# A change to a kernel

A Trainium2 kernel in raw Bass. Each change is traced through the code before it is run; then its result is given, and at the end why.

## The inputs

From the reference program:

~~~python
kernel_name = 'mk_adaln_d1_jaxref_r4_e501ff'
_drawn_inputs = setup_inputs
def setup_inputs(seed: int=0):
    np.random.seed(seed)
    _w = jnp.asarray
    def _L0_attn_setup():
        import jax, jax.numpy as jnp
        import numpy as np
        N_HEAD = 16
        key = jax.random.key(seed)
        k1, k2, k3 = jax.random.split(key, 3)
        B, T, C = (4, 512, 512)
        x = jax.random.normal(k1, (B, T, C), dtype=jnp.float32)
        W_attn = jax.random.normal(k2, (3 * C, C), dtype=jnp.float32) * 0.02
        W_proj = jax.random.normal(k3, (C, C), dtype=jnp.float32) * 0.02
        return {'x': x, 'W_attn': W_attn, 'W_proj': W_proj}
    _L0_attn_in = _L0_attn_setup()
    def _L0_ffn_setup():
        import jax, jax.numpy as jnp
        import numpy as np
        B, P = (32, 64)
        DIMS = [512, 1024, 1024, 512]
        key = jax.random.key(seed)
        ks = jax.random.split(key, 7)
        def lin(k, fan_out, fan_in):
            s = 1.0 / np.sqrt(fan_in)
            return jax.random.uniform(k, (fan_out, fan_in), jnp.float32, -s, s)
        return {'classifier_input': jax.random.normal(ks[0], (B, P, DIMS[0]), jnp.float32), 'W1': lin(ks[1], DIMS[1], DIMS[0]), 'b1': jax.random.uniform(ks[2], (DIMS[1],), jnp.float32, -0.02, 0.02), 'W2': lin(ks[3], DIMS[2], DIMS[1]), 'b2': jax.random.uniform(ks[4], (DIMS[2],), jnp.float32, -0.02, 0.02), 'W3': lin(ks[5], DIMS[3], DIMS[2]), 'b3': jax.random.uniform(ks[6], (DIMS[3],), jnp.float32, -0.02, 0.02)}
    _L0_ffn_in = _L0_ffn_setup()
    _L0_c = _w((lambda *s: np.random.randn(*s).astype(np.float32) * 0.05)(8, 512))
    _L0_wmod = _w((lambda *s: np.random.randn(*s).astype(np.float32) * 0.05)(512, 6 * 512) * 512 ** (-0.5))
    _d = {'L0_attn_x': _L0_attn_in['x'], 'L0_attn_W_attn': _L0_attn_in['W_attn'], 'L0_attn_W_proj': _L0_attn_in['W_proj'], 'L0_ffn_W1': _L0_ffn_in['W1'], 'L0_ffn_b1': _L0_ffn_in['b1'], 'L0_ffn_W2': _L0_ffn_in['W2'], 'L0_ffn_b2': _L0_ffn_in['b2'], 'L0_ffn_W3': _L0_ffn_in['W3'], 'L0_ffn_b3': _L0_ffn_in['b3'], 'L0_c': _L0_c, 'L0_wmod': _L0_wmod}
    _x0 = _d['L0_attn_x']
    _d['L0_attn_x'] = jax.random.normal(jax.random.fold_in(jax.random.key(seed), 1), (8, 512, 512), dtype=_x0.dtype)
    del _x0
    return _d
def setup_inputs(seed=0):
    import zlib
    import numpy as np
    out = dict(_drawn_inputs(seed))
    spreads = {}
    factors = {'L0_attn_W_attn': 8.0,
     'L0_attn_W_proj': 8.0,
     'L0_ffn_W1': 10.56,
     'L0_ffn_b1': 64.0,
     'L0_ffn_b2': 64.0,
     'L0_ffn_b3': 63.723,
     'L0_ffn_W2': 2.973}
    for name, (base, spread) in spreads.items():
        noise = np.random.default_rng([zlib.crc32(name.encode()), seed]).standard_normal(out[name].shape)
        drawn = base * np.exp(spread * noise) if base else spread * noise
        out[name] = jnp.asarray(drawn.astype(out[name].dtype))
    for name, factor in factors.items():
        out[name] = (out[name] * factor).astype(out[name].dtype)
    return out
~~~

## The kernel

This version passes the check below. Parts that the changes do not touch are left out, as marked.

~~~python
from contextlib import ExitStack
import concourse.bass as bass
from concourse import mybir
F32 = mybir.dt.float32
F32R = mybir.dt.float32r
F16 = mybir.dt.float16
BF16 = mybir.dt.bfloat16
ALU = mybir.AluOpType
ACT = mybir.ActivationFunctionType
AX = mybir.AxisListType
P = 128
B, T, C = 8, 512, 512
H, D = 16, 32
F = 1024
NC_ = C // P
# ... lines 16 to 27 left out
def f32(ap):
    return ap.bitcast(F32)
def wait_apart(engine, sem, value, held):
    engine.wait_ge(*held)
    engine.wait_ge(sem, value)
class Memory:
# ... lines 34 to 39 left out
    def sem(self, name):
        return self.ctx.enter_context(self.nc.semaphore(name))
# ... lines 42 to 44 left out
        mem = Memory(nc, ctx)
# ... lines 46 to 71 left out
TURN, QK, V = "turn", "qk", "v"
def qk(f):
    return [(QK, f, c) for c in range(NC_)]
# ... lines 75 to 77 left out
SEQUENCE = [(TURN, c) for c in range(NC_)] + qk(0) + qk(1) + qk(2) + qk(3) + values(0, 0) + values(0, 1) \
    + values(0, 2) + qk(4) + values(0, 3) + qk(5) + qk(6) + qk(7) \
# ... lines 80 to 92 left out
CARRIED = [[item for item, at in zip(SEQUENCE[sum(PER_SLOT):], CARRIED_AT) if at == u] for u in range(UNITS)]
assert sum(PER_SLOT) + len(CARRIED_AT) == len(SEQUENCE)
def last_item(item):
    return item[0] == TURN or item[-1] == (NC_ - 1 if item[0] == QK else 1)
# ... lines 97 to 102 left out
def unit_of(item):
    return item if item[0] == TURN else item[:-1]
# ... lines 105 to 107 left out
def layer_program(nc, mem, x, wqkv_t, c_t, wmod, ident, mod_cols, attn_dram, gate_dram, y_dram, y2_dram, x2_dram,
# ... lines 109 to 140 left out
            gmem = Memory(nc, gate_ctx)
            sign = gmem.sb("gate_sign", [B, 2, C])
            gates = gmem.sb("gates", [B, 2, C])
        stack.append(amem.sb("stack3", [P, 2, 4, T], F32R))
        v = amem.sb("v_parts", [P, NT, H, VW], BF16)
        with ExitStack() as rows_ctx:
            mod_rows = Memory(nc, rows_ctx).sb("mod_rows", [B, 2, 2, C])
        prob = amem.sb("prob", [P, UNITS, 512])
        with ExitStack() as wm_ctx:
            wm = Memory(nc, wm_ctx).sb("wmod_sb", [P, 2, NC_, C])
        prob_hi = amem.sb("prob_hi", [P, 2, UNITS, 512], F16)
        prob_lo = amem.sb("prob_lo", [P, 2, UNITS, 512], F16)
        o_sum = amem.sb("o_sum", [P, 2, NT, 2, D])
        o_rcp = amem.sb("o_rcp", [P, 2, NT, 2, 1])
        o = amem.sb("o_rows", [P, 2, NT, P])
        score_bank, key_bank, lin_bank = amem.banks("score", 2), amem.banks("key_score", 2), amem.banks("lin", 2)
        o_bank, turn_bank = amem.banks("o_bank", 1)[0], amem.banks("turn", 1)[0]
    c_in, gates_out = mem.sem("c_in"), mem.sem("gates_out")
    raw_in = [mem.sem(f"raw_in{k}") for k in range(len(W_ORDER))]
    wm_in = [mem.sem(f"wm_in{j}") for j in range(2)]
    pool_step, exp_done, silu_step, mod_mm, mod_row, mod_turned, mod_taken, gate_row, gate_step, w_hi, w_lo = (
        mem.sem(n) for n in ("pool_step", "exp_done", "silu_step", "mod_mm", "mod_row", "mod_turned", "mod_taken",
                             "gate_row", "gate_step", "w_hi", "w_lo"))
    wm_gate_in = mem.sem("wm_gate_in")
# ... lines 165 to 171 stand in the diff
    score_done, score_taken, max_hi, turn_done, turn_taken = (
        mem.sem(n) for n in ("score_done", "score_taken", "max_hi", "turn_done", "turn_taken"))
    max_in = [mem.sem(f"max_in{p}") for p in range(PAIRS)]
    key_done, prob_ready, lo_dve, lo_pool, pv_done, o_taken, o_scaled, consts, ones_ready = (
        mem.sem(n) for n in ("key_done", "prob_ready", "lo_dve", "lo_pool", "pv_done", "o_taken", "o_scaled",
                             "consts", "ones_ready"))
    o_out = [mem.sem(f"o_out{g}") for g in range(2)]
    LIN_CREDITS, SCORE_CREDITS, KEY_CREDITS, PV_CREDITS, SCALED_CREDITS, V_CREDITS = 2, 2, 2, 4, 2, 2
    O_CREDITS = 1
    STACK_DMAS = 3 * 4
    MOD_STEPS, GATE_STEPS = 2, 8
    WARM_UP = 16
    V_UNITS = 2 * NT
    def lin_no(n, unit):
        return LIN * n + ORDER.index(unit)
    def w_block(tile, k):
        return tile[:, :, W_ORDER[k]:W_ORDER[k] + W_BLOCK]
    def w_part(part, k):
        first = W_ORDER[k]
        if first < 2 * C:
            return wqk[:, part, :, first:first + W_BLOCK]
        return wv[:, part, :, first - 2 * C:first - 2 * C + W_BLOCK]
    def w_ready(f):
        at = (f % 2) * C + f // 2 * P
        return 1 + max(k for k, first in enumerate(W_ORDER) if first <= at < first + W_BLOCK)
    def load_mod(engine, i):
        column, half = MOD_LOADS[i]
        dst, arrived = (wm[:, half], wm_in[half]) if i < 4 else (wm_gate[:], wm_gate_in)
# ... lines 200 to 203 left out
    def turn_bank_of(n, c):
        return score_bank[c - 2] if n == 0 and c >= 2 else lin_bank_of((TURN, c))
    def full_of(n, c):
        return o[:, c - 2].rearrange("p t n -> p (t n)") if n == 0 and c >= 2 else full[:, c % 2, :]
# ... lines 208 to 241 left out
    class Released:
        def query_key_weights(self, engine):
            engine.wait_ge(lin_done, lin_no(B - 1, (QK, 2 * GROUPS - 1)) + 1)
        def unit_reached(self, engine, p, u):
            if p < PAIRS:
                engine.wait_ge(score_done, unit_no(B - 1, p, u) + 1)
            elif p < PAIRS + 2:
                engine.wait_ge(key_done, unit_no(B - 1, p - 2, u) + 1)
        def projections(self, engine):
            engine.wait_ge(lin_done, LIN * B)
        def projections_taken(self, engine):
            engine.wait_ge(lin_taken, LIN_CREDITS + LIN * B)
# ... lines 254 to 258 left out
        def key_scores(self, engine, pair):
            engine.wait_ge(key_done, unit_no(B - 1, pair, UNITS))
# ... lines 261 to 282 left out
    with nc.Block() as block:
        @block.sync
        def _(sp):
            def load_x(n):
                for t in range(NT):
                    sp.dma_start(xt[:, t, :], x[n, t * P:(t + 1) * P, :]).then_inc(x_in[t], 16)
            def load_stack(n, g):
                sp.wait_ge(lin_taken, LIN_CREDITS + lin_no(n, (QK, 2 * g + 1)) + 1)
                if n == 0 and g == 0:
                    sp.sem_inc(stack_in[0], 16 * STACK_DMAS)
                    for j in range(4):
                        for block_row in range(3):
                            load_rows(g, block_row, j, first_stack_in[j])
                    return
                if n == 0 and g == 3:
                    sp.wait_ge(gates_out, 16)
                for block_row in range(3):
                    for j in range(4):
                        load_rows(g, block_row, j, stack_in[g])
            def load_rows(g, block_row, j, arrived):
                q_part, k_part = ((0, 0), (1, 0), (0, 1))[block_row]
                src = f32(qk_parts[32 * j:32 * j + 32, g % 2, :, :, :]).rearrange("p s l n -> p (s l) n")
                step = 2 + k_part - q_part
                sp.dma_start(f32(stack[g][32 * block_row:32 * block_row + 32, :, j, :]),
                             src[:, q_part:q_part + step + 1:step, :]).then_inc(arrived, 16)
            def after_item(n, item):
                if item[0] == QK and item[1] % 2 and last_item(item):
                    load_stack(n, item[1] // 2)
# ... lines 311 to 316 stand in the diff
            for half in range(2):
                sp.wait_ge(mod_mm, half + 1)
                load_mod(sp, 2 + half)
            load_mod(sp, 4)
            for item in before_first():
                after_item(0, item)
            def slot(b, p, first, more):
                if first and p == 0:
                    wait_apart(sp, lin_done, lin_no(b, (TURN, NC_ - 1)) + 1, (o_out[0], 16))
                    load_x(b + 1)
                if p == NEXT_FROM + 1 and b + 2 < B:
                    wait_apart(sp, lin_done, lin_no(b + 1, (TURN, NC_ - 1)) + 1, (o_out[0], 16))
                    load_x(b + 2)
                for u in range(UNITS):
                    if first and (p, u) == (3, 0):
                        sp.wait_ge(gate_step, GATE_STEPS)
                        sp.dma_start(gate_dram.rearrange("b (g n) -> b g n", g=2), gates[:]).then_inc(gates_out, 16)
                    for n, item in work(b, p, u, more):
                        after_item(n, item)
                    done = behind(b, p, 4, first)
                    if u == 1 and done and done[1] % 2:
                        g = done[1] // 2
                        wait_apart(sp, o_scaled, SCALED_CREDITS + PAIRS * done[0] + done[1] + 1, (o_out[0], 16))
                        cols = slice(g * P, (g + 1) * P)
                        sp.dma_start(attn_dram[done[0], :, cols].rearrange("(t p) n -> p t n", p=P),
# ... lines 342 to 353 left out
        def _(pool):
            nc.gpsimd.memset(minus_half[:], -0.5).then_inc(consts, 1)
            nc.gpsimd.memset(ident[:], 0.0).then_inc(pool_step, 1)
            nc.gpsimd.memset(ident_bf[:], 0.0).then_inc(pool_step, 1)
            nc.gpsimd.memset(mask_qk[:], 0.0).then_inc(pool_step, 1)
            nc.gpsimd.memset(mask_kq[:], 0.0).then_inc(pool_step, 1)
            pool.wait_ge(consts, 1)
            pool.wait_ge(pool_step, 4)
            for m in (ident, ident_bf):
                nc.gpsimd.affine_select(out=m[:], in_=m[:], compare_op=ALU.not_equal, fill=1.0, base=0,
                                        pattern=[[-1, P]], channel_multiplier=1).then_inc(pool_step, 1)
            nc.gpsimd.affine_select(out=mask_qk[:], in_=mask_qk[:], compare_op=ALU.is_ge, fill=MASKED, base=0,
                                    pattern=[[-1, P]], channel_multiplier=1).then_inc(pool_step, 1)
            nc.gpsimd.affine_select(out=mask_kq[:], in_=mask_kq[:], compare_op=ALU.is_ge, fill=MASKED, base=0,
                                    pattern=[[1, P]], channel_multiplier=-1).then_inc(pool_step, 1)
            pool.sem_inc(lo_pool, len(LO_ON_POOL))
            pool.sem_inc(o_scaled, SCALED_CREDITS)
            def ones(g):
                pool.wait_ge(ones_ready, g + 1)
                nc.gpsimd.memset(f32(stack[g][3 * D:3 * D + 2, 1, :, :]), 1.0).then_inc(ones_ready, 1)
            def inverse_deviation(n):
                pool.wait_ge(var_ready, n + 1)
                nc.gpsimd.tensor_tensor(rstd[:], var_eps[:], minus_half[:], ALU.pow).then_inc(rstd_ready, 1)
            nc.gpsimd.memset(v[:, :, :, 3 * D:VW], 1.0).then_inc(ones_ready, 1)
            ones(0)
            pool.wait_ge(ones_ready, 2)
            inverse_deviation(0)
# ... lines 381 to 386 stand in the diff
                if item[0] != V or not last_item(item):
                    return
                g, t = item[1:3]
                hs = slice(g * H // 2, (g + 1) * H // 2)
                rest = full[:, ORDER.index((V, g, t)) % 2, 0:C // 2].rearrange("p (h d) -> p h d", d=D)
                pool.wait_ge(v_mid_ready, v_no(n, g, t) + 1)
                nc.gpsimd.tensor_tensor(v[:, t, hs, 0:D], rest, v[:, t, hs, 2 * D:3 * D], ALU.subtract)\
# ... lines 394 to 399 stand in the diff
            pool.wait_ge(ones_ready, 3)
            def values_until(p):
                return V_CREDITS + sum(item[0] == V and last_item(item)
                                       for item in before_first() + [i for q in range(p) for s in WORK[q] for i in s])
            def slot(b, p, first, more):
                if first and p == 1:
                    pool.wait_ge(w_lo, len(W_ORDER))
                    pool.wait_ge(v_split, values_until(1))
                    ones(2)
                    pool.wait_ge(ones_ready, 4)
                if first and p == 4:
                    pool.wait_ge(mod_mm, 6)
                    pool.wait_ge(gates_out, 16)
                    pool.wait_ge(v_split, values_until(4))
                    pool.wait_ge(lo_pool, 3 * len(LO_ON_POOL))
                    ones(3)
                    pool.wait_ge(ones_ready, 1 + GROUPS)
                for u in range(UNITS):
                    key = behind(b, p, 2, first)
                    if key and u in LO_ON_POOL:
                        pool.wait_ge(prob_ready, KEY_CREDITS + unit_no(*key, u) + 1)
                        nc.gpsimd.tensor_tensor(prob_lo[:, key[1] % 2, u, :], prob[:, u, :],
                                                prob_hi[:, key[1] % 2, u, :], ALU.subtract).then_inc(lo_pool, 1)
                    done = behind(b, p, 4, first)
# ... lines 424 to 443 left out
        def _(act):
# ... lines 445 to 447 left out
            act.sem_inc(prob_ready, KEY_CREDITS)
            act.sem_inc(turn_taken, 1)
            act.sem_inc(max_in[PAIRS - 1], 32)
            def modulate(n, c):
                if c == 0:
                    act.wait_ge(mod_ready, n + 1)
                if c < 2:
                    act.wait_ge(v_split, V_CREDITS - 1 + c + V_UNITS * n)
                elif n:
                    act.wait_ge(h_low, NC_ * n + c - 1)
                nc.scalar.activation(full_of(n, c), turn_bank_of(n, c)[:], ACT.Identity,
                                     scale=mod_now[:, NC_ + c:NC_ + c + 1], bias=mod_now[:, c:c + 1])\
                    .then_inc(lin_act, 1)
            def qk_hi(f):
                nc.scalar.copy(qk_parts[:, f // 2 % 2, f % 2, 0, :], lin_bank_of((QK, f))[:]).then_inc(lin_act, 1)
            def v_high_parts(n, g, t):
# ... lines 464 to 466 left out
                nc.scalar.copy(v[:, t, hs, D:2 * D], heads(lin_bank_of((V, g, t))[:, 0:C // 2])).then_inc(lin_act, 1)
                act.wait_ge(lin_taken, LIN_CREDITS + lin_no(n, (V, g, t)) + 1)
                nc.scalar.copy(v[:, t, hs, 2 * D:3 * D], heads(full[:, ORDER.index((V, g, t)) % 2, 0:C // 2]))\
                    .then_inc(v_mid_ready, 1)
            def after_item(n, item, very_first=False):
# ... lines 472 to 474 left out
                if item[0] == QK and item[1] % 2 == 0 and not (very_first and item[1] < 4):
                    g = item[1] // 2
                    act.wait_ge(stack_in[(g - 2) % GROUPS], 16 * STACK_DMAS * (n + 1 if g >= 2 else n))
                    if n == 0 and g == 2:
                        for j in range(4):
                            act.wait_ge(first_stack_in[j], 16 * 3)
                act.wait_ge(lin_done, lin_no(n, unit) + 1)
                if item[0] == TURN:
                    modulate(n, item[1])
                elif item[0] == QK:
                    qk_hi(item[1])
                else:
                    v_high_parts(n, item[1], item[2])
            def weights_high(k):
                act.wait_ge(raw_in[k], 16)
                nc.scalar.copy(w_part(0, k), w_block(raw, k)).then_inc(w_hi, 1)
            act.wait_ge(c_in, 16)
            nc.scalar.activation(silu[:], cc[:], ACT.Exp, scale=-1.0).then_inc(exp_done, 1)
            def take_row(s, j):
                act.wait_ge(mod_mm, 2 * s + j + 1)
                nc.scalar.copy(mod_rows[:, s, j], key_bank[j][0:B, :]).then_inc(mod_row, 1)
            def take_gate(g):
                act.wait_ge(mod_mm, 4 + g + 1)
                act.wait_ge(w_lo, len(W_ORDER))
# ... lines 499 to 509 stand in the diff
                    for k in range(3, len(W_ORDER)):
                        weights_high(k)
            def slot(b, p, first, more):
                if first and p == 2:
                    act.wait_ge(mod_turned, 2)
                for u in range(UNITS):
                    if first and p == 0 and u in (2, 4):
                        take_row(1, u // 2 - 1)
                    if first and (p, u) == (1, 2):
                        take_gate(0)
                        load_mod(act, 5)
                    if first and (p, u) == (2, 3):
                        take_gate(1)
                    key = behind(b, p, 2, first)
                    if key:
                        n, q = key
                        bank = key_bank[(UNITS * q + u) % 2]
                        act.wait_ge(key_done, unit_no(n, q, u) + 1)
                        if u == 0:
                            act.wait_ge(pv_done, PV_CREDITS + H * n + 2 * (q - 2) + 2)
                        nc.scalar.activation(prob_hi[:, q % 2, u, :], bank[:], ACT.Exp, scale=SOFTMAX_SCALE,
                                             bias=P_SHIFT)
                        if u in LO_ON_DVE:
                            act.wait_ge(lo_dve, len(LO_ON_DVE) * (PAIRS * n + q) + LO_ON_DVE.index(u) + 1)
# ... lines 534 to 551 left out
        def _(dve):
            dve.sem_inc(lin_taken, LIN_CREDITS)
            dve.sem_inc(v_split, V_CREDITS)
            dve.sem_inc(score_taken, SCORE_CREDITS)
            dve.sem_inc(lo_dve, len(LO_ON_DVE))
            dve.sem_inc(o_taken, O_CREDITS)
# ... lines 558 to 567 left out
            def take_mod(n):
                nc.vector.tensor_copy(mod_now[:], mod_cols[:, 0, :, n]).then_inc(mod_ready, 1)
            def normalise(n, tiles):
                dve.wait_ge(rstd_ready, n + 1)
                for t in tiles:
                    nc.vector.tensor_scalar(xt[:, t, :], xt[:, t, :], mean_var[:, t, 0:1], rstd[:, t:t + 1],
                                            ALU.subtract, ALU.mult).then_inc(x_norm, 1)
            def h_high(n, c):
                nc.vector.tensor_scalar(h[:, 0, c, :], turn_bank_of(n, c)[:], mod_now[:, NC_ + c:NC_ + c + 1],
                                        mod_now[:, c:c + 1], ALU.mult, ALU.add).then_inc(lin_taken, 1)
            def qk_lo(f):
                nc.vector.tensor_tensor(qk_parts[:, f // 2 % 2, f % 2, 1, :], lin_bank_of((QK, f))[:],
                                        f32(qk_parts[:, f // 2 % 2, f % 2, 0, :]), ALU.subtract).then_inc(lin_taken, 1)
            def heads(ap):
                return ap.rearrange("p (h d) -> p h d", d=D)
            def v_rest(n, g, t):
                hs = slice(g * H // 2, (g + 1) * H // 2)
                before = v_before(g, t)
                if before:
                    dve.wait_ge(v_split, V_CREDITS + V_UNITS * n + before)
                rest = heads(full[:, ORDER.index((V, g, t)) % 2, 0:C // 2])
                nc.vector.tensor_tensor(rest, heads(lin_bank_of((V, g, t))[:, 0:C // 2]), v[:, t, hs, D:2 * D],
                                        ALU.subtract).then_inc(lin_taken, 1)
            def after_item(n, item):
# ... lines 592 to 598 stand in the diff
                if item[0] == QK:
# ... lines 600 to 605 stand in the diff
                                        ALU.subtract).then_inc(w_lo, 1)
            def take_columns(s):
                dve.wait_ge(mod_turned, s + 1)
                at = s * 2 * NC_ * B
                made = o_bank[:, at:at + 2 * NC_ * B].rearrange("p (j b) -> p j b", b=B)
                nc.vector.tensor_copy(mod_cols[:, s, 0:NC_, :], made[:, 0:NC_]).then_inc(mod_taken, 1)
                nc.vector.tensor_scalar_add(mod_cols[:, s, NC_:2 * NC_, :], made[:, NC_:2 * NC_], 1.0)\
                    .then_inc(mod_taken, 1)
            def gate_part(g, i):
                made = 4 * g
                if i == 0:
                    dve.wait_ge(gate_row, g + 1)
                    nc.vector.tensor_scalar(sign[:, g], gates[:, g], 0.0, 0.5, ALU.is_ge, ALU.subtract)\
                        .then_inc(gate_step, 1)
                elif i == 1:
                    dve.wait_ge(gate_step, made + 1)
                    nc.vector.tensor_tensor(gates[:, g], gates[:, g], sign[:, g], ALU.mult).then_inc(gate_step, 1)
                elif i == 2:
                    dve.wait_ge(gate_step, made + 2)
                    nc.vector.tensor_scalar(gates[:, g], gates[:, g], GATE_FLOOR / 2, 4.0, ALU.max, ALU.mult)\
                        .then_inc(gate_step, 1)
                else:
                    dve.wait_ge(gate_step, made + 3)
                    nc.vector.tensor_tensor(gates[:, g], gates[:, g], sign[:, g], ALU.mult).then_inc(gate_step, 1)
            dve.wait_ge(exp_done, 1)
            nc.vector.tensor_scalar_add(silu[:], silu[:], 1.0).then_inc(silu_step, 1)
            dve.wait_ge(silu_step, 1)
            nc.vector.reciprocal(silu[:], silu[:]).then_inc(silu_step, 1)
            dve.wait_ge(silu_step, 2)
            nc.vector.tensor_tensor(silu[:], silu[:], cc[:], ALU.mult).then_inc(silu_step, 1)
# ... lines 636 to 649 stand in the diff
            def gather_output(n, q, hh):
                dve.wait_ge(pv_done, PV_CREDITS + H * n + 2 * q + hh + 1)
                if hh == 0:
                    dve.wait_ge(o_scaled, PAIRS * n + q + 1)
                parts = o_bank[:, 0:NT * VW].rearrange("p (t w) -> p t w", t=NT)
                nc.vector.tensor_reduce(o_sum[:, q % 2, :, hh, :],
                                        parts[:, :, 0:3 * D].rearrange("p t (k d) -> p t d k", k=3),
                                        axis=AX.X, op=ALU.add)
                nc.vector.reciprocal(o_rcp[:, q % 2, :, hh, :], parts[:, :, 3 * D:VW]).then_inc(o_taken, 1)
            def slot(b, p, first, more):
                for u in range(UNITS):
                    if first and p == 0 and u in (1, 3):
                        weights_low(4 + u // 2)
                    if first and (p, u) == (2, 0):
                        take_columns(1)
                    if first and p in (2, 3) and u:
                        gate_part(p - 2, u - 1)
                    turned = behind(b, p, 1, first)
                    if u == 2 and turned:
                        n, q = turned
                        dve.wait_ge(turn_done, PAIRS * n + q + 1)
                        dve.wait_ge(max_in[(q - 1) % PAIRS], 32 * (n + 1 if q else n))
                        nc.vector.tensor_scalar_mul(max_rows[:, 0, :], turn_bank[0:2 * NT, 0:P], -1.0)\
                            .then_inc(max_hi, 1)
                        dve.wait_ge(max_hi, PAIRS * n + q + 1)
                        nc.vector.scalar_tensor_tensor(
                            out=max_rows[:, 1, :], in0=turn_bank[0:2 * NT, 0:P], scalar=-1.0,
                            in1=f32(max_rows[:, 0, :]), op0=ALU.mult, op1=ALU.subtract).then_inc(turn_taken, 1)
# ... lines 678 to 692 left out
                    if key and u in LO_ON_DVE:
                        dve.wait_ge(prob_ready, KEY_CREDITS + unit_no(*key, u) + 1)
                        nc.vector.tensor_tensor(prob_lo[:, key[1] % 2, u, :], prob[:, u, :],
                                                prob_hi[:, key[1] % 2, u, :], ALU.subtract).then_inc(lo_dve, 1)
                    for n, item in work(b, p, u, more):
                        after_item(n, item)
                    stats_of = row_step(STATS_AT, SECOND_STATS_AT, b, p, u)
                    if stats_of:
                        n, t = stats_of
                        row_stats(n, (t,))
                        if t == NT - 1:
                            variance(n)
                            take_mod(n)
                    rows_of = row_step(NORM_AT, SECOND_NORM_AT, b, p, u)
                    if rows_of:
                        n, t = rows_of
                        normalise(n, (t,))
                    if not more:
                        early(p, u)
            early, mlp_rest = mlp_dve(dve)
            over_batches(dve, slot)
            mlp_rest()
        @block.tensor
        def _(pe):
            def turn(n, c):
                if c == 0:
                    pe.wait_ge(x_norm, NT * (n + 1))
                bank = turn_bank_of(n, c)
                for t in range(NT):
# ... lines 722 to 729 stand in the diff
                for k, (wl, hl) in enumerate(TERMS):
                    mm = nc.tensor.matmul(lin_bank_of((QK, f))[:], wqk[:, wl, c, at:at + P], h[:, hl, c, :],
                                          start=(c == 0 and k == 0), stop=(c == NC_ - 1 and k == 2))
                return mm
            def v_terms(n, g, t, i):
                at = g * C // 2
                if isinstance(n, int) and n == 0 and i == 0:
                    pe.wait_ge(w_lo, 1 + W_ORDER.index(2 * C + at))
                for c in (2 * i, 2 * i + 1):
                    for k, (wl, hl) in enumerate(TERMS):
                        mm = nc.tensor.matmul(lin_bank_of((V, g, t))[:, 0:C // 2], h[:, hl, c, t * P:(t + 1) * P],
                                              wv[:, wl, c, at:at + C // 2],
                                              start=(c == 0 and k == 0), stop=(c == NC_ - 1 and k == 2))
                return mm
# ... lines 744 to 749 stand in the diff
                    mm = turn(n, item[1])
                elif item[0] == QK:
                    mm = qk_terms(n, item[1], item[2])
                else:
                    mm = v_terms(n, *item[1:])
                if last_item(item):
                    mm.then_inc(lin_done, 1)
            def warm_up():
                for _ in range(WARM_UP):
                    nc.tensor.matmul(score_bank[0][:], ident_bf[:], ident_bf[:].unsqueeze(1).broadcast_to([P, NT, P]),
                                     start=True, stop=True)
            def condition_row(bank, weights):
                for c in range(NC_):
                    mm = nc.tensor.matmul(bank[0:B, :], silu[:, c, :], weights[:, c, :],
                                          start=(c == 0), stop=(c == NC_ - 1))
                mm.then_inc(mod_mm, 1)
            def mod_row_of(s, j):
                pe.wait_ge(wm_in[j], 16 * (s + 1))
                if s:
                    pe.wait_ge(mod_row, j + 1)
                condition_row(key_bank[j], wm[:, j])
            def mod_columns(s):
                for j in (SHIFT, SCALE):
                    pe.wait_ge(mod_row, 2 * s + j + 1)
                    for block in range(NC_):
                        at = ((s * 2 + j) * NC_ + block) * B
                        mm = nc.tensor.transpose(o_bank[:, at:at + B], mod_rows[:, s, j, block * P:(block + 1) * P],
                                                 ident[0:B, 0:B])
                mm.then_inc(mod_turned, 1)
            def gate_row_of(g):
                pe.wait_ge(wm_gate_in, 16 * (g + 1))
                if g == 0:
                    pe.wait_ge(mod_row, 3)
                else:
                    pe.wait_ge(mod_taken, 2 * MOD_STEPS)
                condition_row((key_bank[0], o_bank)[g], wm_gate)
            pe.sem_inc(pv_done, PV_CREDITS)
            pe.wait_ge(pool_step, 8)
            warm_up()
            pe.wait_ge(silu_step, 3)
# ... lines 790 to 796 stand in the diff
                    mod_columns(0)
            def masks(b, p, u, key):
                if p < PAIRS:
                    bank = score_bank[(UNITS * p + u) % 2]
                    pe.wait_ge(score_taken, unit_no(b, p, u) + 1)
                    nc.tensor.matmul(diagonals(bank, u, False), ident_bf[:], mask_for(mask_qk, u),
                                     start=True, stop=False, skip_group_check=True)
                if key:
                    bank = key_bank[(UNITS * key[1] + u) % 2]
                    pe.wait_ge(prob_ready, unit_no(*key, u) + 1)
                    nc.tensor.matmul(diagonals(bank, u, True), ident_bf[:], mask_for(mask_kq, u),
                                     start=True, stop=False, skip_group_check=True)
            def scores_by_query(b, p, u):
                bank = score_bank[(UNITS * p + u) % 2]
                if u == 0:
                    pe.wait_ge(stack_in[p // 2], 16 * STACK_DMAS * (b + 1))
                if b == 0 and p < 2 and u in (0, 2):
                    pe.wait_ge(first_stack_in[2 * p + u // 2], 16 * 3)
                for _, hh, t, col in (r for r in BY_QUERY if r[0] == u):
                    head, n = 2 * p + hh, P * (t + 1)
                    rows = stack[head // 4][0:3 * D, :, head % 4, :]
                    mm = nc.tensor.matmul(bank[:, col:col + n], rows[:, 0, t * P:(t + 1) * P], rows[:, 1, 0:n],
                                          start=False, stop=True,
                                          skip_group_check=True)
                mm.then_inc(score_done, 1)
# ... lines 822 to 947 left out
def mlp(nc, mem, x, attn_dram, gate_dram, y_dram, y2_dram, x2_dram, wproj_t, w1_t, w2_t, w3_t, b1_c, b2_c, b3, ident,
        mod_cols, out, stats, mean_var, var_eps, rstd, minus_half, b1_cols, b2_cols, shift, released):
    middle_ctx, contract_ctx = ExitStack(), ExitStack()
    with middle_ctx:
        mmem = Memory(nc, middle_ctx)
        w2_pairs = {s: twins(mmem, f"w2_{s}", [P, 2, 4, 512]) for s in (1, 5, 2, 0, 4, 3, 6)}
        w2_whole, w2 = ({s: pair[i] for s, pair in w2_pairs.items()} for i in range(2))
# ... lines 955 to 961 left out
    with contract_ctx:
# ... lines 963 to 969 left out
        w3_whole, w3 = ({s: pair[i] for s, pair in w3_pairs.items()} for i in range(2))
# ... lines 971 to 977 left out
    w1_whole, w1 = zip(*(twins(mem, f"w1_{s}", [P, 2, 2, 512]) for s in range(STEPS)))
# ... lines 979 to 992 left out
    ring_whole, ring = zip(*(twins(mem, f"op{i}", [P, 2, 4, HB]) for i in range(3)))
# ... lines 994 to 997 left out
    late_whole, late = zip(first_op, second_op, third_op, fourth_op, fifth_op, sixth_op, seventh_op)
# ... lines 999 to 1002 left out
    const_in, gb_in = mem.sem("const_in"), mem.sem("gb_in")
    at_in = mem.sem("at_in")
    proj_in = [mem.sem(f"proj_in{i}") for i in range(2)]
    w1_in = [mem.sem(f"w1_in{i}") for i in range(4)]
    w2_in = [mem.sem(f"w2_in{i}") for i in range(5)]
    w3_in = [mem.sem(f"w3_in{i}") for i in range(4)]
    ga_in = [mem.sem(f"ga_in{i}") for i in range(2)]
    x_in = [mem.sem(f"res_in{i}") for i in range(2)]
    x2_out = [mem.sem(f"x2_out{i}") for i in range(2)]
    blk_in = [mem.sem(f"blk_in{i}") for i in range(4)]
    y_out = [mem.sem(f"y_out{i}") for i in range(4)]
    y2_out = [mem.sem(f"y2_out{i}") for i in range(STEPS)]
    late_in = [mem.sem(f"late_in{i}") for i in range(STEPS)]
    xs_in, xs_out = mem.sem("xs_in"), mem.sem("xs_out")
    x2_in = [mem.sem(f"x2_in{i}") for i in range(2)]
    gate_in = [mem.sem(f"gate_in{i}") for i in range(2)]
    out_done = [mem.sem(f"out_done{i}") for i in range(2)]
    (w_sum, w_hi, w_ready, att_hi, att_lo, proj_taken, x2_ready, aggr_done, var_ready, rstd_ready, x_norm, rows_act,
     gb_b3_ready, xs_ready, minus_mean, aux_done, op_hi, op_ready, op_sum, prod_done, p1_done, post_done, relu_done, g_done,
     add_done, y_sum, consts) = (mem.sem(n) for n in (
# ... lines 1023 to 1069 left out
    def sync_side(sp):
# ... lines 1071 to 1095 left out
        def load_block(n, i):
# ... lines 1097 to 1103 left out
            elif i >= 2:
# ... lines 1105 to 1118 left out
        def load_late(n, s):
# ... lines 1120 to 1122 left out
            elif s in (0, 5):
                sp.wait_ge(op_sum, sum_no(n - 1, 3) + 1)
                sp.wait_ge(op_ready, op_no(n - 1, {0: 0, 5: 6}[s]) + 1)
            elif s == 6:
# ... lines 1127 to 1336 left out
    def act_side(act):
# ... lines 1338 to 1360 left out
        def hi(n, s):
# ... lines 1362 to 1365 left out
            elif s in RAW_OPS:
# ... lines 1367 to 1370 left out
            elif s in TEMP_OPS:
# ... lines 1372 to 1378 left out
        def first_product(n):
            for half in halves(n):
# ... lines 1381 to 1383 left out
                elif half == 0 and n > B:
                    act.wait_ge(y2_out[5], 16 * min(n - B, B))
                    act.wait_ge(y_sum, 4 * min(n - B, B) - 2)
                elif half == 0 and n:
                    act.wait_ge(y_out[C22], 16 * n)
                nc.scalar.copy(part(p1, n, half), bank_of(n, 0, half)[:]).then_inc(p1_done, 1)
        def relu(n, i):
            bias = (b1_cols, b2_cols)[layer(n)]
            for m in range(4):
                here = made[i][:, m // 2, m % 2 * HB:m % 2 * HB + HB]
                src = here
                if i == C11:
# ... lines 1396 to 1400 left out
                    elif m == 0 and n:
                        act.wait_ge(y_out[C11], 16 * n)
                    src = acc["a"][m // 2][:, m % 2 * HB:m % 2 * HB + HB]
                elif m % 2 == 0:
# ... lines 1405 to 1419 left out
        def w2_hi(s):
            for half in range(2):
# ... lines 1422 to 1427 left out
                elif s == 0:
                    act.wait_ge(w_sum, SUMS_W1 + 4)
                elif s == 1:
                    act.wait_ge(w_sum, SUMS_W2)
                elif s == 2:
                    act.wait_ge(w_ready, W_NO[(MIDDLE, 4, 1)] + 1)
                elif s == 3:
                    act.wait_ge(w2_in[4], 16)
                elif s == 6:
                    act.wait_ge(prod_done, done_no(B - 1, 5, 1) + 1)
                    src = w2_whole[5][:, 0, c]
                elif s == 5:
# ... lines 1440 to 1564 left out
    def dve_side(dve):
        def turned_lo(k, c):
            dve.wait_ge(att_hi, NC_ * k + c + 1)
            nc.vector.tensor_tensor(turned[:, 1, c, :], aux_bank[AUX_NO[(TURNED, k, c)] % 2][:],
                                    f32(turned[:, 0, c, :]), ALU.subtract).then_inc(att_lo, 1)
# ... lines 1570 to 1597 left out
        def first_op_sum(n):
# ... lines 1599 to 1602 left out
            nc.vector.tensor_tensor(temp_view(n, 0), block(n, 1), block(n, 0), ALU.subtract).then_inc(op_sum, 1)
        def second_op_sum(n):
# ... lines 1605 to 1607 left out
            nc.vector.tensor_tensor(op_whole(n, 1), block(n, 3), temp_view(n, 0), ALU.subtract).then_inc(op_sum, 1)
        def sixth_op_sum(n):
# ... lines 1610 to 1613 left out
            nc.vector.tensor_tensor(temp_view(n, 1), op_whole(n, 1), block(n, 2), ALU.subtract).then_inc(op_sum, 1)
        def third_op_sum(n):
            ring_wait(dve, n, 2)
            nc.vector.tensor_tensor(op_whole(n, 2), block(n, 3), block(n, 1), ALU.subtract).then_inc(op_sum, 1)
        def late_sums(n, which):
            k = n - B
            if which == 0:
# ... lines 1621 to 1623 left out
                nc.vector.tensor_tensor(s3[:], c11[:], u2[:], ALU.subtract).then_inc(y_sum, 1)
                dve.wait_ge(y_sum, 4 * k + 1)
                nc.vector.tensor_tensor(u2[:], u2[:], p1[:], ALU.add).then_inc(y_sum, 1)
            else:
# ... lines 1628 to 1630 left out
                nc.vector.tensor_tensor(s2[:], u2[:], c11[:], ALU.subtract).then_inc(y_sum, 1)
# ... lines 1632 to 1634 left out
                nc.vector.tensor_tensor(s4[:], u3[:], s2[:], ALU.subtract).then_inc(y_sum, 1)
# ... lines 1636 to 1644 left out
        def lo(n, s):
            whole_value = op_whole(n, s)
            if layer(n) < CONTRACT:
                if s in RAW_OPS:
                    whole_value = block(n, RAW_OPS[s])
                elif s in TEMP_OPS:
                    whole_value = temp_view(n, TEMP_OPS[s])
            dve.wait_ge(op_hi, op_no(n, s) + 1)
            nc.vector.tensor_tensor(op(n, s)[:, 1], whole_value, f32(op(n, s)[:, 0]), ALU.subtract)\
                .then_inc(op_ready, 1)
        def buffer_free(n, i):
            if n >= CONTRACT * B + 2:
                dve.wait_ge(add_done, 4 * (n - 2 - CONTRACT * B) + RELU_ORDER.index(i) + 1)
            elif n > B:
# ... lines 1659 to 1665 left out
            elif n:
# ... lines 1667 to 1689 left out
        def make_c21(n):
            for half in halves(n):
                dve.wait_ge(prod_done, done_no(n, 5, half) + 1)
                dve.wait_ge(post_done, post_no(n, Y22, half) + 1)
                nc.vector.tensor_tensor(part(u3, n, half), part(u3, n, half), bank_of(n, 5, half)[:], ALU.subtract)\
# ... lines 1695 to 1700 left out
        def proj_lo(half):
            c = 2 * half
            dve.wait_ge(w_hi, W_NO[("proj", half)] + 1)
            nc.vector.tensor_tensor(wproj[:, 1, c:c + 2], wproj_whole[:, 1, c:c + 2], f32(wproj[:, 0, c:c + 2]),
                                    ALU.subtract).then_inc(w_ready, 1)
        def w1_lo(s):
            dve.wait_ge(w_hi, W_NO[(EXPAND, s)] + 1)
            nc.vector.tensor_tensor(w1[s][:, 1], w1_whole[s][:, 1], f32(w1[s][:, 0]), ALU.subtract)\
                .then_inc(w_ready, 1)
        def w1_sum(step):
            a11, a12, a22, a21 = w1_whole[0][:, 1], w1_whole[2][:, 0], w1_whole[5][:, 1], w1_whole[3][:, 1]
            if step == 0:
# ... lines 1713 to 1715 left out
                nc.vector.tensor_tensor(w1_whole[2][:, 1], a11, a12, ALU.subtract).then_inc(w_sum, 1)
            elif step == 1:
# ... lines 1718 to 1720 left out
            elif step == 2:
                dve.wait_ge(w_sum, 2)
                nc.vector.tensor_tensor(w1_whole[1][:, 1], w1_whole[4][:, 1], a11, ALU.subtract).then_inc(w_sum, 1)
            else:
# ... lines 1725 to 1727 left out
                nc.vector.tensor_tensor(w1_whole[6][:, 1], a21, w1_whole[1][:, 1], ALU.subtract).then_inc(w_sum, 1)
        def w2_sum(step, parts=(0, 1)):
# ... lines 1730 to 1740 left out
            elif step == 1:
                dve.wait_ge(w2_in[0], 16)
                dve.wait_ge(w_sum, SUMS_W1 + 2)
                for c in (0, 2):
                    nc.vector.tensor_tensor(s2w[:, c:c + 2], s1[:, c:c + 2], a11[:, c:c + 2], ALU.subtract)\
                        .then_inc(w_sum, 1)
            elif step == 2:
                dve.wait_ge(x2_out[(B - 1) % 2], 16 * (B // 2))
                dve.wait_ge(x_norm, NT * B)
                for c in [2 * half for half in parts]:
                    nc.vector.tensor_tensor(s3w[:, c:c + 2], a11[:, c:c + 2], a21[:, c:c + 2], ALU.subtract)\
                        .then_inc(w_sum, 1)
            else:
# ... lines 1754 to 1756 left out
                for c in [2 * half for half in parts]:
                    nc.vector.tensor_tensor(s4w[:, c:c + 2], a12[:, c:c + 2], s2w[:, c:c + 2], ALU.subtract)\
                        .then_inc(w_sum, 1)
        def w3_sum(step):
# ... lines 1761 to 1763 left out
            if step == 0:
# ... lines 1765 to 1767 left out
                nc.vector.tensor_tensor(t1, w3_raw, b11, ALU.subtract).then_inc(w_sum, 1)
                dve.wait_ge(w3_in[3], 16)
                nc.vector.tensor_tensor(t3, b22, w3_raw, ALU.subtract).then_inc(w_sum, 1)
                dve.wait_ge(w_sum, SUMS_W2 + 1)
                nc.vector.tensor_tensor(t2, b22, t1, ALU.subtract).then_inc(w_sum, 1)
            else:
# ... lines 1774 to 1776 left out
                nc.vector.tensor_tensor(t4, t2, b21, ALU.subtract).then_inc(w_sum, 1)
        def w2_lo(s, parts=(0, 1)):
            for half in parts:
# ... lines 1780 to 1782 left out
                nc.vector.tensor_tensor(w2[s][:, 1, c], value, f32(w2[s][:, 0, c]), ALU.subtract)\
                    .then_inc(w_ready, 1)
        def w3_lo(s):
            dve.wait_ge(w_hi, W_NO[(CONTRACT, s)] + 1)
            nc.vector.tensor_tensor(w3[s][:, 1], w3_whole[s][:, 1], f32(w3[s][:, 0]), ALU.subtract)\
# ... lines 1788 to 2025 left out
    def pe_side(pe):
# ... lines 2027 to 2069 left out
        def sum_free(n, s, half):
            if s == 0 and n:
                if layer(n) < CONTRACT:
                    pe.wait_ge(relu_done, relu_no(n - 1, C11, 2 * half + 1) + 1)
                elif n < CONTRACT * B + 2:
# ... lines 2075 to 2077 left out
            if s in (1, 2) and n:
# ... lines 2079 to 2081 left out
                elif n < CONTRACT * B + 2:
# ... lines 2083 to 2172 left out
~~~

## The check

Each version is built for the chip and then run in the instruction-level simulator with its race detector on. The run must end, and the outputs must be finite and agree with the reference within bounds. A version can fail by a data race, a semaphore race, a deadlock, NaN or inf, wrong values, a read of memory that it has not written, or a refusal by the build. The simulator fills memory that was never written with NaN and refuses most reads of bytes that still belong to an earlier tile.

## Change 1, to the kernel above

~~~diff
--- before.py
+++ after.py
@@ -165,7 +165,8 @@
     x_in = [mem.sem(f"x_in{t}") for t in range(NT)]
     aggr_done, var_ready, rstd_ready, x_norm, mod_ready = (
         mem.sem(n) for n in ("aggr_done", "var_ready", "rstd_ready", "x_norm", "mod_ready"))
-    lin_done, lin_act, lin_taken, h_low = (mem.sem(n) for n in ("lin_done", "lin_act", "lin_taken", "h_low"))
+    lin_done, lin_act, lin_taken, h_low, first_low = (
+        mem.sem(n) for n in ("lin_done", "lin_act", "lin_taken", "h_low", "first_low"))
     v_mid_ready, v_split = (mem.sem(n) for n in ("v_mid_ready", "v_split"))
     stack_in = [mem.sem(f"stack_in{g}") for g in range(GROUPS)]
     first_stack_in = [mem.sem(f"first_stack_in{j}") for j in range(4)]
@@ -311,6 +312,7 @@
             for g in range(2):
                 sp.sem_inc(o_out[g], 16)
             load_x(0)
+            sp.wait_ge(wm_in[1], 16)
             for k, first in enumerate(W_ORDER):
                 sp.dma_start(w_block(raw, k), wqkv_t.rearrange("(c p) n -> p c n", p=P)[:, :, first:first + W_BLOCK])\
                     .then_inc(raw_in[k], 16)
@@ -381,6 +383,10 @@
             def low_part(n, item):
                 if item[0] == TURN:
                     c = item[1]
+                    if n == 0 and c % 2:
+                        return
+                    if n == 0:
+                        pool.wait_ge(lin_act, lin_no(n, item) + 1)
                     pool.wait_ge(lin_taken, LIN_CREDITS + lin_no(n, item) + 1)
                     nc.gpsimd.tensor_tensor(h[:, 1, c, :], full_of(n, c), f32(h[:, 0, c, :]), ALU.subtract)\
                         .then_inc(h_low, 1)
@@ -394,6 +400,9 @@
                     .then_inc(v_split, 1)
             for item in before_first():
                 low_part(0, item)
+            pool.wait_ge(h_low, NC_ // 2)
+            pool.wait_ge(first_low, NC_ // 2)
+            pool.sem_inc(h_low, NC_ // 2)
             pool.wait_ge(h_low, NC_)
             pool.wait_ge(v_split, V_CREDITS + sum(item[0] == V and last_item(item) for item in before_first()))
             ones(1)
@@ -499,11 +508,9 @@
                 nc.scalar.copy(gates[:, g], (key_bank[0], o_bank)[g][0:B, :]).then_inc(gate_row, 1)
             for j in range(2):
                 take_row(0, j)
-            weights_high(0)
+                weights_high(j)
             for item in before_first():
                 after_item(0, item, very_first=True)
-                if item == (TURN, 1):
-                    weights_high(1)
                 if item == (TURN, NC_ - 1):
                     weights_high(2)
                 if item == (QK, 1, NC_ - 1):
@@ -592,7 +599,11 @@
                 if not last_item(item):
                     return
                 if item[0] == TURN:
-                    dve.wait_ge(lin_act, lin_no(n, item) + 1)
+                    if n:
+                        dve.wait_ge(lin_act, lin_no(n, item) + 1)
+                    else:
+                        dve.wait_ge(mod_ready, 1)
+                        dve.wait_ge(lin_done, lin_no(n, item) + 1)
                     h_high(n, item[1])
                     return
                 dve.wait_ge(lin_act, lin_no(n, unit_of(item)) + 1)
@@ -600,6 +611,11 @@
                     qk_lo(item[1])
                 else:
                     v_rest(n, item[1], item[2])
+            def first_low_part(c):
+                dve.wait_ge(lin_act, lin_no(0, (TURN, c)) + 1)
+                dve.wait_ge(lin_taken, LIN_CREDITS + lin_no(0, (TURN, c)) + 1)
+                nc.vector.tensor_tensor(h[:, 1, c, :], full_of(0, c), f32(h[:, 0, c, :]), ALU.subtract)\
+                    .then_inc(first_low, 1)
             def weights_low(k):
                 dve.wait_ge(w_hi, k + 1)
                 nc.vector.tensor_tensor(w_part(1, k), w_block(raw, k), f32(w_part(0, k)),
@@ -636,14 +652,16 @@
             row_stats(0, range(NT))
             variance(0)
             normalise(0, range(NT))
+            weights_low(0)
             take_columns(0)
             dve.wait_ge(mod_taken, 2)
             take_mod(0)
-            weights_low(0)
             for item in before_first():
                 after_item(0, item)
                 if item == (TURN, 1):
                     weights_low(1)
+                if item[0] == TURN and item[1] % 2:
+                    first_low_part(item[1])
                 if item == (QK, 1, NC_ - 1):
                     weights_low(2)
             weights_low(3)
@@ -722,8 +740,10 @@
                     mm = nc.tensor.transpose(bank[:, t * P:(t + 1) * P], xt[:, t, c * P:(c + 1) * P], ident[:])
                 return mm
             def qk_terms(n, f, c):
-                if f == 0:
+                if f == 0 and n:
                     pe.wait_ge(h_low, NC_ * n + c + 1)
+                elif f == 0:
+                    pe.wait_ge((h_low, first_low)[c % 2], c // 2 + 1)
                 if isinstance(n, int) and n == 0 and c == 0:
                     pe.wait_ge(w_lo, w_ready(f))
                 at = (f % 2) * C + (f // 2) * P
@@ -744,6 +764,7 @@
             def do_item(n, item):
                 if n == 0 and item in (qk(0)[0], qk(1)[0]):
                     pe.wait_ge(lin_taken, LIN_CREDITS + item[1] + 1)
+                    pe.wait_ge(lin_act, item[1] + 1)
                 elif (item[0] == TURN or item[-1] == 0) and not (n == 0 and item[0] == TURN):
                     pe.wait_ge(lin_taken, lin_no(n, unit_of(item)) + 1)
                 if item[0] == TURN:
@@ -790,7 +811,7 @@
             for j in (SHIFT, SCALE):
                 mod_row_of(0, j)
             first_items = before_first()
-            first_items[NC_:3 * NC_] = [item for pair in zip(qk(0), qk(1)) for item in pair]
+            first_items[NC_:3 * NC_] = [(QK, f, c) for half in ((0,), (1,), (2, 3)) for f in (0, 1) for c in half]
             for item in first_items:
                 do_item(0, item)
                 if item == (TURN, 1):
~~~

### Trace

1. The diff, hunk by hunk.
   - A semaphore `first_low` is added.
   - SP waits `wm_in[1] >= 16` between `load_x(0)` and the weight-block loads.
   - Pool `low_part`: for n=0 it skips odd TURN columns, and even ones gain a `lin_act` wait.
   - Pool after `before_first()`: waits on `h_low` 2 and `first_low` 2, then `sem_inc(h_low, 2)`.
   - ACT: `weights_high(0)` and `weights_high(1)` now each follow a `take_row`.
   - DVE `after_item`: for n=0 a TURN waits `mod_ready` and `lin_done`, no longer `lin_act`.
   - DVE: new `first_low_part(c)` for c=1,3; `weights_low(0)` moves ahead of `take_columns(0)`.
   - PE `qk_terms`: for n=0, f=0 it waits alternately on `h_low` and `first_low`.
   - PE `do_item`: an added `lin_act` wait for the first items of QK 0 and QK 1.
   - PE: the first eight QK items are reordered.

2. SP wait. Could SP block its own producer? The printed SP code issues loads 2, 3 and 4 (`load_mod(sp, 2 + half)`, `load_mod(sp, 4)`), and ACT issues load 5. Loads 0 and 1 are issued in lines left out. They are not on SP before this point, since the printed SP body runs from `sem_inc(o_out[g], 16)` through `load_x(0)`. PE already needed `wm_in[1] >= 16` for its second row before SP could pass `mod_mm` 2, so the producer does not depend on that later SP work. The next increment of `wm_in[1]`, load 3, is issued by SP itself after the wait, so 16 has one meaning.

3. Start-up cycle check.
   - PE does condition row 0 (`mod_mm` 1) and row 1 (`mod_mm` 2), then TURN 0, which waits `x_norm` 4.
   - ACT does `take_row(0,0)`, then `weights_high(0)` on `raw_in[0]`, `take_row(0,1)`, and `weights_high(1)` on `raw_in[1]`. None of these needs DVE's later steps.
   - DVE does `normalise` (giving `x_norm` 4), `weights_low(0)` on `w_hi >= 1`, then `take_columns(0)` on `mod_turned` 1. PE posts that after TURN 1 with `mod_row` 2.
   - ACT's `modulate(0,0)` then waits `mod_ready` 1 from `take_mod(0)`.
   - Every arrow points backward, and the weight DMAs are released by wm load 1, which waits for none of this. No cycle is present.

4. Later weights. `weights_low(1)` sits after TURN 1 on DVE and needs `w_hi >= 2`, which ACT has posted before its TURN work. `weights_high(2)` follows TURN 3 on ACT and `weights_low(2)` follows QK 1 on DVE. These keep their order.

5. `h_low` counting. For n=0 Pool increments for c=0 and c=2, reaching 2. DVE's `first_low` reaches 2 for c=1 and c=3.
   - PE at f=0: c=0 waits `h_low` 1, c=1 `first_low` 1, c=2 `h_low` 2, c=3 `first_low` 2.
   - Can the `sem_inc` of 2 meet one of those waits early? It runs only after `pool.wait_ge(h_low, NC_ // 2)`, when 2 is already reached by completed instructions.
   - After it the value is 4. For n=1 all four columns increment, so PE's `NC_ * n + c + 1` waits 5..8 and ACT's `NC_ * n + c - 1` waits 5 and 6 for c=2,3. The base is right.

6. Reordered QK items: (0,0), (0→f=1,0), (0,1), (1,1), (0,2), (0,3), (1,2), (1,3). Does f=1, which has no low-part wait, read an unready column? Each c of f=1 comes after the same c of f=0 on the same queue. `start` at c=0 and `stop` at c=3 still come first and last for each f. QK 0 and QK 1 use different lin banks, as the alternation before the change already needed.

7. `h` and `full` data. `first_low_part(1)` waits `lin_act` 2 and `lin_taken` LIN_CREDITS+2 = 4. So ACT's `full[:, 1]` and DVE's own `h[:, 0, 1]` have landed, which covers the same-engine read-after-write. For c=3 the values are 4 and 6, reading `o[:, 1]`. Pool's c=0 and c=2 now need the explicit `lin_act`, because `lin_taken` no longer implies ACT finished; the added line supplies it. Later V writes into `full` follow PE's V matmuls, which follow the waits of step 5.

8. `h_high` at n=0 reads `mod_now` as pointer scalars. `dve.wait_ge(mod_ready, 1)` covers this, and `lin_done` c+1 covers the transposes. A later `take_mod` overwrites `mod_now`, but DVE has by then waited `lin_act >= 4`, so ACT's four reads are done.

9. Bank release. TURN 0 and 1 are in the lin banks. QK 0 and QK 1 overwrite them after `lin_taken` 3 or 4 and the new `lin_act` 1 or 2, so both readers are covered. TURN 2 and 3 lie in the score banks, whose first masks pass on credits. Is ACT's read finished? PE has by then passed `h_low` 2 (Pool saw `lin_act` 3) and `first_low` 2 (DVE saw `lin_act` 4). QK 2 waits `lin_taken` 7, which is past `qk_lo(0)` and so past `lin_act` 5. All of these are ordered.

10. The removed `lin_act` wait also kept ACT's `modulate` and DVE's `h_high` from reading one turn bank together. Now, for c=0, both wait for `mod_ready` 1 and `lin_done` 1, then both read all of lin bank 0. The Trainium skill's PSUM page counts two engines reading one bank and quadrant at once as a collision on the chip. Is it a race in the check? Neither access writes the bank, so no order changes a value, and every write of it is ordered by step 9. Whether the simulator's detector counts a pair of reads as a conflict is not settled by any printed line. This stays the open risk.

11. Legality. The new DVE `tensor_tensor` has all operands in SBUF (`full`/`o`, `h`) and the same views the Pool form used. One more semaphore is added; the total cannot be formed from the printed lines, and growth is one.

12. Weighing. The counts, releases and start-up order all close. The riskiest new access is the simultaneous ACT and DVE read of the turn bank at n=0. For values it is closed by the PE line `pe.wait_ge(lin_act, item[1] + 1)` together with `first_low`. If the detector treats read against read as a bank conflict, the failure would be B, at TURN 0. The likelier forecast is a pass, with that reservation.

Verdict before the run: it passes the check (chance of passing: 60 in 100).

### Result

The version failed with a data race.

~~~text
PsumBankConflict: PSUM bank conflict (core 0): DVE READ(lin0) and the earlier Activation READ(lin0) both use PSUM bank 4, partitions 0-31, and nothing orders them: the earlier instruction is Activation instruction #9 and engine DVE is only synchronized with Activation instructions through #7.
Prior Instruction I-2369 : ACT Activation wait:S[v_split]>=1 out=[dt.float32@full_set:[[1024, 128], [1, 512]]] in=[dt.float32@lin0_set:[[512, 128], [1, 512]], dt.float32@mod_now_set:[[8, 128], [1, 1]], dt.float32@mod_now_set+4:[[8, 128], [1, 1]], 0] func=ActivationFunctionType.Identity  update:S[lin_act]++1
Current Instruction I-5720 : DVE TensorScalarPtr wait:S[lin_done]>=1 out=[dt.float32r@h_parts_set:[[4096, 128], [1, 512]]] in=[dt.float32@lin0_set:[[512, 128], [1, 512]], dt.float32@mod_now_set+4:[[8, 128], [1, 1]], dt.float32@mod_now_set:[[8, 128], [1, 1]]] op0=AluOpType.mult reverse0=False op1=AluOpType.add reverse1=False apply_transpose=False is_tensor_scalar_addr=False is_scalar_tensor_tensor=False is_tensor_tensor_scan=False negate_second_output=False  update:S[lin_taken]++1
~~~

## Trying a fix

Step 10 found this: DVE's `h_high(0, 0)` (wait `lin_done` 1) and ACT's `modulate(0, 0)`, instruction #9, both read `lin0`, PSUM bank 4. DVE is synchronized only through ACT #7. Columns 1 to 3 repeat the pair, so one ordering wait must cover all four.

~~~diff
--- before.py
+++ after.py
@@ -465,4 +465,6 @@
                 elif n:
                     act.wait_ge(h_low, NC_ * n + c - 1)
+                if n == 0:
+                    act.wait_ge(lin_taken, LIN_CREDITS + lin_no(n, (TURN, c)) + 1)
                 nc.scalar.activation(full_of(n, c), turn_bank_of(n, c)[:], ACT.Identity,
                                      scale=mod_now[:, NC_ + c:NC_ + c + 1], bias=mod_now[:, c:c + 1])\
~~~

At n=0 ACT reads a turn bank only after DVE's `h_high` on that column: `lin_taken` 3 to 6. DVE keeps its new waits. No cycle appears: `h_high(0, c)` needs `mod_ready` and `lin_done`, and `first_low_part(1)` needs `lin_act` 2, reachable after `lin_taken` 4. PE still waits for ACT's reads through `lin_act`, `h_low` and `first_low`. The remaining risk is a second fault, in the low-part handover or the left-out lines. Chance of passing: 85 in 100.

The patched version passed the check.

The run confirms that one order per turn bank is enough; the patched version was not run on a chip. The patch cures the fault: DVE reads first, ACT second, in all four columns. It gives up the overlap of those two reads, which is the conflict itself. ACT's reads of columns 2 and 3 now also wait for the DVE work queued ahead of `h_high(0, 2)`, `weights_low(1)` and `first_low_part(1)`. The change's other lines stay. For the TURN columns at n=0 `lin_act` now implies `lin_taken`, so the `lin_taken` wait in `first_low_part` is redundant.

## Why change 1 failed

The checker requires an order between accesses of different engines to the same PSUM bank and partitions, reads included. Before the change, DVE's `dve.wait_ge(lin_act, lin_no(n, item) + 1)` made the two readers take turns; the change removes it at n=0.

A chip would likely be harmed too: the Trainium skill's PSUM page measured ScalarE-read with VectorE-read on one bank and quadrant as `PSUM_COLLISION`, status 1004, with mostly wrong data where they overlap.

The trace in hindsight. Step 10 had the right pair and the right bank and cited the collision, then left it open with "Neither access writes the bank, so no order changes a value". That assumes a memory-race rule for PSUM. The Trainium skill's PSUM page says that reads against reads are included and that colliding readers mostly get wrong data, so overlap can change values. Step 12 repeats the error by calling the reads closed "for values" through PE waits, which only order the later overwrite. In step 8, "DVE has by then waited `lin_act >= 4`" holds through `first_low_part(3)`. The `h_low` and `first_low` counts of step 5 and the waits of step 7 stand, and the patched version keeps that scheme.

To carry over. When a wait that orders two of TensorE, ScalarE and VectorE is removed, check whether both touch the same PSUM bank and quadrant: two accesses with nothing left to order them are a conflict, even where both are reads.
